# A change to a kernel

A Trainium2 kernel in raw Bass. Each change is traced through the code before it is run; then its result is given, and at the end why.

## The inputs

The reference program's inputs, by name, type and shape:

~~~text
L0_attn_hidden_states: float32 [4, 512, 512]
L0_attn_attention_mask: int32 [2, 1024]
L0_attn_ln_g: float32 [512]
L0_attn_ln_b: float32 [512]
L0_attn_Wq: float32 [512, 512]
L0_attn_bq: float32 [512]
L0_attn_Wqa: float32 [512, 512]
L0_attn_bqa: float32 [512]
L0_attn_Wk: float32 [512, 512]
L0_attn_bk: float32 [512]
L0_attn_Wka: float32 [512, 512]
L0_attn_bka: float32 [512]
L0_attn_Wv: float32 [512, 512]
L0_attn_bv: float32 [512]
L0_ffn_gate_w: int32 [2048, 512]
L0_ffn_gate_scale: float32 [2048]
L0_ffn_up_w: int32 [2048, 512]
L0_ffn_up_scale: float32 [2048]
L0_ffn_down_w: int32 [512, 2048]
L0_ffn_down_scale: float32 [512]
L1_attn_Wq: float32 [512, 2048]
L1_attn_Wk: float32 [512, 2048]
L1_attn_Wv: float32 [512, 2048]
L1_attn_Wz: float32 [512, 2048]
L1_attn_Wa: float32 [512, 16]
L1_attn_Wb: float32 [512, 16]
L1_attn_conv_q_w: float32 [2048, 4]
L1_attn_conv_k_w: float32 [2048, 4]
L1_attn_conv_v_w: float32 [2048, 4]
L1_attn_norm_w: float32 [2048]
L1_attn_Wout: float32 [2048, 512]
L1_ffn_Wg: float32 [8, 512, 512]
L1_ffn_Wu: float32 [8, 512, 512]
L1_ffn_Wd: float32 [8, 512, 512]
L1_ffn_Wr: float32 [512, 8]
L1_ffn_temperature: float32 [1]
~~~

## The kernel

This version passes the check below. Parts that the changes do not touch are left out, as marked.

~~~python
import math
from contextlib import ExitStack, contextmanager
import numpy as np
import concourse.bass as bass
from concourse import mybir
F32 = mybir.dt.float32
F32R = mybir.dt.float32r
I32 = mybir.dt.int32
ALU = mybir.AluOpType
ACT = mybir.ActivationFunctionType
AX = mybir.AxisListType
P = 128
BATCH, SEQ, HID = 4, 512, 512
TOK = BATCH * SEQ
KC = HID // P
NTT = TOK // P
TPB = SEQ // P
HEADS, HDIM, LAGS = 16, 128, 4
# ... lines 19 to 25 left out
def f32(ap):
    return ap.bitcast(F32)
def product(pe, out, left, right, first=True, last=True):
    n = len(left)
    for k in range(n):
# ... lines 31 to 33 left out
        done = pe.matmul(out, ll, rh, start=False, stop=last and k == n - 1)
    return done
# ... lines 36 to 44 left out
def wait_apart(eng, sem, value):
    eng.wait_ge(sem, value)
    if not isinstance(value, int):
        eng.nop(nofuse=True)
class Chain:
    def __init__(self, eng, sem, base=0, apart=False):
        self.eng, self.sem, self.n, self.base, self.apart = eng, sem, 0, base, apart
    def link(self, ins):
        ins.then_inc(self.sem, 1)
# ... lines 54 to 59 left out
class Norm(Part):
    def __init__(self, nc, ctx, name, mem, rows=None, banks=None, normalise=True, rms=None, store=None):
        sem = Sems(nc, name)
        self.mem, self.normalise, self.turn, self.rms, self.store = mem, normalise, banks is not None, rms, store
        self.rows = rows
        self.turned = banks and [b.rearrange("p (k n) -> p k n", n=P) for b in banks]
        small = lambda what, shape: ctx.enter_context(nc.sbuf_tensor(f"{name}_{what}", shape, F32))
        self.stats, self.mv = small("stats", [P, TPB, 6]), small("mv", [P, TPB, 2])
        self.std, self.rstd = small("std", [P, TPB]), small("rstd", [P, TPB])
        if rms:
            self.ms = small("ms", [P, NTT])
            self.saved, self.res, self.ssum = rms
            self.s_ms = sem("ms")
            self.s_root = sem("root")
# ... lines 74 to 78 left out
        self.s_std = sem("std")
        self.s_row = sem("row")
        self.s_xn = sem("xn")
        self.s_turn = sem("turn")
        self.s_hi = sem("hi")
        self.s_lo = sem("lo")
        self.s_store = sem("store")
    def row(self, g, t):
        return self.mem["x_tok"][:, bass.ds((g * TPB + t) * HID, HID)]
    def load(self, sp, g):
        for t in range(TPB):
            sp.dma_start(self.res[t], self.saved[:, bass.ds((g * TPB + t) * HID, HID)]).then_inc(self.s_res, 16)
# ... lines 91 to 93 left out
    def sync(self, sp):
        if self.rms:
            with sp.Fori(1, BATCH) as g:
                wait_apart(sp, self.s_sum, g * TPB)
                self.load(sp, g)
        if self.store is not None:
            with sp.Fori(0, BATCH) as g:
                wait_apart(sp, self.s_row, g * TPB + TPB)
                sp.dma_start(self.store.rearrange("(j p) n -> p j n", p=P)[:, bass.ds(g * TPB, TPB), :],
                             self.mem["x_tok"][:, bass.ds(g * (TPB * HID), TPB * HID)]
                             .rearrange("p (j n) -> p j n", n=HID)).then_inc(self.s_store, 16)
            sp.wait_ge(self.s_store, 16 * BATCH)
    def statistics(self, dve, g):
        if self.rms:
            wait_apart(dve, self.s_res, (g + 1) * (16 * TPB))
            for t in range(TPB):
                dve.scalar_tensor_tensor(self.row(g, t), self.row(g, t), self.ms[:, bass.ds(g * TPB + t, 1)],
                                         self.res[t], op0=ALU.mult, op1=ALU.add).then_inc(self.s_sum, 1)
            wait_apart(dve, self.s_sum, g * TPB + TPB)
        for t in range(TPB):
            dve.bn_stats(self.stats[:, t, :], self.row(g, t)).then_inc(self.s_stat, 1)
        wait_apart(dve, self.s_stat, g * TPB + TPB)
        for t in range(TPB):
# ... lines 117 to 141 stand in the diff
            dve.wait_ge(self.s_ms, 1)
# ... lines 143 to 166 stand in the diff
                           ALU.pow).then_inc(self.s_std, 1)
    def gpsimd(self, pool):
        half = self.mem["minus_half"]
        if self.rms:
            pool.wait_ge(self.s_ms, 2)
            pool.tensor_tensor(self.ms[:, :], self.ms[:, :], half[:, 0:NTT], ALU.pow).then_inc(self.s_root, 1)
        if self.normalise:
            with pool.Fori(0, BATCH) as g:
                self.root(pool, g)
    def scalar(self, act):
        if self.turn:
            with act.Fori(0, BATCH) as g:
                for t in range(TPB):
# ... lines 180 to 185 stand in the diff
                for t in range(TPB):
                    pe.wait_ge(self.s_xn, g * TPB + (t + 1))
                    pe.wait_ge(self.s_lo, g * TPB + (t + 1))
                    for k in range(KC):
                        last = pe.transpose(self.turned[t][:, k, :], self.rows[t][:, k * P:(k + 1) * P],
                                            self.mem["ident"][:, :])
                    last.then_inc(self.s_turn, 1)
            pe.wait_ge(self.s_lo, NTT + TPB)
def gated_units(nc, name, mem, w_gate, w_up, w_down, units, before, name_after, scales=None, expert_weight=None,
                store=None):
    x_tok, xT_hi, xT_lo = mem["x_tok"], mem["xT_hi"], mem["xT_lo"]
    quantised = scales is not None
    with phase(nc) as ctx:
        sem = Sems(nc, name)
        def sb(what, shape, dt=F32):
            return ctx.enter_context(nc.sbuf_tensor(f"{name}_{what}", shape, dt))
        def bank(what):
            return ctx.enter_context(nc.psum_tensor(f"{name}_{what}", [P, 512], F32))
# ... lines 204 to 219 left out
        U = [bank(f"U{r}") for r in range(2)]
        D = [bank(f"D{r}") for r in range(TPB)]
# ... lines 222 to 233 left out
        s_acc = sem("acc")
        spare = [flat[1][m][:, k * HID:(k + 1) * HID] for m in range(3) for k in range(W // HID)]
        spare += [t[:, :] for t in (*gated, *inner)]
        s_ahead = sem("ahead")
        ahead = before(ctx, spare, [w_hi[1][0][:, k * HID:(k + 1) * HID] for k in range(2)],
                       [b[:, :] for b in (*D, *G, *U)])
        after = Norm(nc, ctx, name_after, mem, store=store)
        NB = 2
        CH = FPU * BATCH
# ... lines 243 to 247 left out
        def weight_split_hi(act, pair, u, p):
            for m in range(3):
                if quantised:
                    act.wait_ge(s_deq, u * 3 + (m + 1))
                elif m == 0:
                    act.wait_ge(s_raw[p], pair * 48 + 48)
                act.activation(w_hi[p][m][:, :], flat[p][m], ACT.Copy).then_inc(s_whi, 1)
        with nc.Block() as block:
            @block.sync
            def _(sp):
# ... lines 258 to 260 left out
                def load(u, p):
                    for m, w in enumerate((w_gate, w_up, w_down)):
                        src = w[u, :, :] if isinstance(u, int) else w[bass.ds(u, 1), :, :].rearrange("a p n -> (a p) n")
                        sp.dma_start(raw[p][m][:, :], src).then_inc(s_raw[p], 16)
                for part in ahead:
                    part.early(sp)
                load(0, 0)
                for part in ahead:
                    part.sync(sp)
# ... lines 270 to 275 left out
                after.sync(sp)
            @block.tensor
            def _(pe):
                for part in ahead:
                    part.tensor(pe)
                pe.sem_inc(s_ahead, 1)
                pe.sem_inc(s_d, 2 * TPB)
                def gate_up(u, t, p):
# ... lines 284 to 286 left out
                    for f in range(FPU):
                        r = u * CH + (t * FPU + f)
                        pe.wait_ge(s_h, r + 1)
                        cols = slice(t * SEQ, (t + 1) * SEQ)
                        for m, (out, done) in enumerate(((G, s_g), (U, s_u))):
                            left = [(w_hi[p][m][:, k * UNIT + f * P:k * UNIT + (f + 1) * P],
                                     w_lo[p][m][:, k * UNIT + f * P:k * UNIT + (f + 1) * P]) for k in range(KC)]
                            right = [(xT_hi[:, k, cols], xT_lo[:, k, cols]) for k in range(KC)]
                            product(pe, out[f][:, :], left, right).then_inc(done, 1)
                def down(u, t, p):
                    s = u * BATCH + t
                    pe.wait_ge(s_hlo, s * FPU + 2 + FPU)
                    for tt in range(TPB):
                        pe.wait_ge(s_acc, s * TPB + (tt + 1))
# ... lines 301 to 305 left out
                def body(i, last):
                    steps = [(2 * i + p, t, p) for p in range(2) for t in range(BATCH)]
                    for n, step in enumerate(steps):
                        if n + 1 < len(steps):
                            gate_up(*steps[n + 1])
                        elif not last:
                            gate_up(2 * i + 2, 0, 0)
                        down(*step)
                rotated(pe, lambda: gate_up(0, 0, 0), body)
            @block.scalar
# ... lines 316 to 325 stand in the diff
                        r = u * CH + (t * FPU + f)
                        act.wait_ge(s_g, r + 1)
                        wait_apart(act, s_h, r + 1)
                        if quantised:
                            sc = scale_gate[:, bass.ds(u * FPU + f, 1)]
                            act.activation(gated[f][:, :], G[f][:, :], ACT.Silu, scale=sc).then_inc(s_silu, 1)
# ... lines 332 to 334 left out
                        act.wait_ge(s_d, (u * BATCH + t) * TPB + TPB)
                        act.activation(in_hi[t % 2][:, f, :], inner[f][:, :], ACT.Copy).then_inc(s_hhi, 1)
                def body(i, last):
                    for p in range(2):
                        for t in range(BATCH):
                            step(2 * i + p, t, p)
                            if t == 1 and not (last and p):
                                act.wait_ge(s_d, (2 * i + p) * (BATCH * TPB) + 2 * TPB)
                                weight_split_hi(act, i + p, 2 * i + p + 1, 1 - p)
                rotated(act, lambda: None, body)
            @block.gpsimd
            def _(pool):
                pool.sem_inc(s_hlo, 2)
                def weight_split_lo(u, p):
                    for m in range(3):
                        pool.wait_ge(s_whi, u * 3 + (m + 1))
                        pool.tensor_tensor(w_lo[p][m][:, :], flat[p][m], f32(w_hi[p][m][:, :]),
                                           ALU.subtract).then_inc(s_wlo, 1)
                for part in ahead:
                    part.gpsimd(pool)
                weight_split_lo(0, 0)
                def body(i, last):
                    for p in range(2):
                        for t in range(BATCH):
                            for f in range(FPU):
                                r = (2 * i + p) * CH + (t * FPU + f)
                                pool.wait_ge(s_hhi, r + 1)
                                pool.tensor_tensor(in_lo[t % 2][:, f, :], inner[f][:, :],
# ... lines 363 to 370 stand in the diff
                dve.sem_inc(s_h, NB)
                dve.sem_inc(s_acc, TPB)
                def dequantise(pair, p):
                    dve.wait_ge(s_raw[p], pair * 48 + 48)
                    for m in range(2):
                        dve.tensor_scalar(flat[p][m], raw[p][m][:, :], 128.0, None,
                                          ALU.subtract).then_inc(s_deq, 1)
                    for f in range(FPU):
                        last = dve.scalar_tensor_tensor(flat[p][2][:, f * HID:(f + 1) * HID],
                                                        raw[p][2][:, f * HID:(f + 1) * HID], 128.0,
                                                        scale_down[:, :], op0=ALU.subtract, op1=ALU.mult)
                    last.then_inc(s_deq, 1)
                def inner_chunks(u, t, p):
                    for f in range(FPU):
# ... lines 385 to 388 left out
                        if quantised:
                            ins = dve.scalar_tensor_tensor(inner[f][:, :], U[f][:, :],
                                                           scale_up[:, bass.ds(u * FPU + f, 1)], gated[f][:, :],
                                                           op0=ALU.mult, op1=ALU.mult)
                        else:
                            ins = dve.tensor_tensor(inner[f][:, :], U[f][:, :], gated[f][:, :], ALU.mult)
                        ins.then_inc(s_h, 1)
                def add(u, t, p, e):
                    for tt in range(TPB):
                        s = (u * BATCH + t) * TPB + tt
                        dve.wait_ge(s_d, s + 2 * TPB + 1)
                        dve.wait_ge(s_acc, s + 1)
                        j = t * TPB + tt
                        row = x_tok[:, j * HID:(j + 1) * HID]
                        if expert_weight is None:
                            ins = dve.tensor_tensor(row, D[tt][:, :], row, ALU.add)
                        else:
                            ins = dve.scalar_tensor_tensor(row, D[tt][:, :],
                                                           expert_weight[:, bass.ds(e + j * EXPERTS, 1)], row,
                                                           op0=ALU.mult, op1=ALU.add)
                        ins.then_inc(s_acc, 1)
                if quantised:
                    dve.wait_ge(s_const, 48)
# ... lines 412 to 417 stand in the diff
                        if n + 1 < len(steps):
                            inner_chunks(*steps[n + 1])
                        elif not last:
# ... lines 421 to 430 stand in the diff
        eng.wait_ge(sem, value)
def pooled_attention(nc, mem, x, w, biases):
    x_tok, ident = mem["x_tok"], mem["ident"]
    NAMES = ("q", "qa", "k", "ka", "v")
    SCALE = 1.0 / math.sqrt(HID)
    with phase(nc) as ctx:
        sem = Sems(nc, "pool")
        def sb(what, shape, dt=F32):
            return ctx.enter_context(nc.sbuf_tensor(f"pool_{what}", shape, dt))
# ... lines 440 to 452 left out
        stats, mv = sb("stats", [P, TPB, 6]), sb("mv", [P, TPB, 2])
        var, rstd = sb("var", [P, TPB]), sb("rstd", [P, TPB])
# ... lines 455 to 457 left out
        turned = [ctx.enter_context(nc.psum_tensor(f"pool_turned{j}", [P, TPB, P], F32)) for j in range(2)]
# ... lines 459 to 489 left out
        def place(kind, b, m):
# ... lines 491 to 493 left out
            return n if isinstance(b, int) and b == 0 else FRONT + (b - 1) * SLOT + 2 * KC + n
        def in_slots(eng, prologue, slot):
            prologue()
            with eng.Fori(0, BATCH - 1) as i:
                slot(i, i + 1)
            slot(BATCH - 1, None)
        with nc.Block() as block:
            @block.sync
            def _(sp):
                view = x_tok[:, :].rearrange("p (j n) -> p j n", n=HID)
                def row(b):
                    sp.dma_start(view[:, b * TPB:(b + 1) * TPB, :],
                                 x[b, :, :].rearrange("(j p) n -> p j n", p=P)).then_inc(s_x, 16)
                    sp.wait_ge(s_x, (b + 1) * 16)
# ... lines 508 to 511 left out
                row(0)
                for n in ORDER[1:]:
                    weight(n)
                for b in range(1, BATCH):
                    row(b)
            @block.tensor
            def _(pe):
# ... lines 519 to 529 left out
                def turn(b):
                    pe.wait_ge(s_n1, b * N1 + N1)
                    for k in range(KC):
                        until(pe, s_hf, b * KC + (k - 1))
                        for t in range(TPB):
                            last = pe.transpose(turned[k % 2][:, t, :], xn[:, t, k * P:(k + 1) * P], ident[:, :])
# ... lines 536 to 572 left out
            def _(act):
# ... lines 574 to 578 left out
                def split_hi(n):
                    act.wait_ge(s_raw[n], 16)
                    act.activation(w_hi[n][:, :, :], staging[n][:, :, :], ACT.Copy).then_inc(s_whi, 1)
# ... lines 582 to 584 left out
                def turn(b, first=False):
                    for k in range(KC):
# ... lines 587 to 593 left out
                        act.activation(h_hi[:, k, :], hf[k % 2][:, :], ACT.Copy).then_inc(s_hhi, 1)
                def queries_and_keys(b, first=False):
                    for m in range(KC):
# ... lines 597 to 603 left out
                        act.activation(m_hi[:, m, :], qf[:, m, :], ACT.Copy).then_inc(s_qhi, 1)
# ... lines 605 to 609 left out
                def exponentials(kind, b, column, free_sem, free_value):
                    for m in range(KC):
                        src = bank(kind, b, m)
                        if free_sem is not None:
# ... lines 614 to 616 left out
                def split_mixed(b):
                    for m in range(KC):
                        act.wait_ge(s_p1, b * ROW + (m + 1) * 6)
                        act.wait_ge(s_mm, place("qa", b, KC - 1) + 1)
                        act.activation(m_hi[:, m, :], mixed[:, m, :], ACT.Copy).then_inc(s_mhi, 1)
# ... lines 622 to 642 left out
            def _(pool):
                def weight_lo(at):
                    n = ORDER[at]
                    pool.wait_ge(s_whi, at + 1)
                    pool.tensor_tensor(w_lo[n][:, :, :], staging[n][:, :, :], f32(w_hi[n][:, :, :]),
                                       ALU.subtract).then_inc(s_wlo_p, 1)
                def split_lo(hi_sem, lo_sem, hi, lo, src, b):
                    for m in range(KC):
                        pool.wait_ge(hi_sem, b * KC + (m + 1))
                        pool.tensor_tensor(lo[:, m, :], src(m), f32(hi[:, m, :]), ALU.subtract).then_inc(lo_sem, 1)
                def root(b, steps, n, src, out, done):
                    pool.wait_ge(steps, b * n + 3 * TPB)
                    pool.tensor_tensor(out[:, :], src[:, :], mem["minus_half"][:, 0:TPB], ALU.pow).then_inc(done, 1)
# ... lines 656 to 674 left out
            def _(dve):
                dve.sem_inc(s_p2, 1)
                dve.sem_inc(s_add, 2)
                def row(b, t):
                    return x_tok[:, (b * TPB + t) * HID:(b * TPB + t + 1) * HID] if isinstance(b, int) else \
                        x_tok[:, bass.ds(b * (TPB * HID) + t * HID, HID)]
                def weight_lo(at):
                    n = ORDER[at]
                    dve.wait_ge(s_whi, at + 1)
                    dve.tensor_tensor(w_lo[n][:, :, :], staging[n][:, :, :], f32(w_hi[n][:, :, :]),
                                      ALU.subtract).then_inc(s_wlo_d, 1)
                def first_norm(b, first=False):
                    wait_apart(dve, s_x, b * 16 + 16)
                    at = b * N1
                    for t in range(TPB):
                        dve.bn_stats(stats[:, t, :], row(b, t)).then_inc(s_n1, 1)
                    for t in range(TPB):
                        wait_apart(dve, s_n1, at + (t + 1))
                        dve.bn_aggr(mv[:, t, :], stats[:, t, :]).then_inc(s_n1, 1)
                    for t in range(TPB):
                        dve.wait_ge(s_n1, at + (TPB + t + 1))
                        dve.tensor_scalar(var[:, t:t + 1], mv[:, t, 1:2], LN_EPS, None, ALU.add).then_inc(s_n1, 1)
# ... lines 697 to 699 left out
                    for t in range(TPB):
                        dve.tensor_scalar(xn[:, t, :], row(b, t), mv[:, t, 0:1], rstd[:, t:t + 1],
                                          ALU.subtract, ALU.mult).then_inc(s_n1, 1)
                def pooling(kind, b, m, sem_, at, gain, by, out):
# ... lines 704 to 706 left out
                    chain.link(dve.tensor_tensor_scan(cum[:, :], ones[:, :].to_broadcast([P, SEQ]), e[:, :], 0.0, ALU.mult, ALU.add))
                    chain.link(dve.reciprocal(cum[:, :], cum[:, :]))
                    chain.link(dve.tensor_tensor(e[:, :], e[:, :], cum[:, :], ALU.mult))
                    chain.link(dve.tensor_tensor(e[:, :], e[:, :], gain, ALU.mult))
                    chain.link(dve.tensor_tensor_scan(cum[:, :], ones[:, :].to_broadcast([P, SEQ]), e[:, :], 0.0, ALU.mult, ALU.add))
                    chain.link(dve.tensor_tensor(out, cum[:, :], by, ALU.mult))
# ... lines 713 to 721 left out
                def second_norm(b):
                    at = b * N2
                    for t in range(TPB):
                        dve.wait_ge(s_b, b * TPB + (t + 1))
                        dve.tensor_tensor(row(b, t), row(b, t), back[t % 2][:, :], ALU.add).then_inc(s_add, 1)
                        wait_apart(dve, s_add, b * TPB + (t + 3))
                        dve.bn_stats(stats2[:, t, :], row(b, t)).then_inc(s_n2, 1)
# ... lines 729 to 735 left out
                    for t in range(TPB):
                        dve.tensor_scalar(row(b, t), row(b, t), mv2[:, t, 0:1], rstd2[:, t:t + 1],
                                          ALU.subtract, ALU.mult).then_inc(s_n2, 1)
# ... lines 739 to 746 left out
                def slot(b, nxt):
                    if nxt is not None:
# ... lines 749 to 751 left out
                    if nxt is not None:
                        first_pooling(nxt)
                in_slots(dve, prologue, slot)
class Projection(Part):
    def __init__(self, nc, ctx, name, mem, w, n, by_token, n_tok, parts, plain, banks, by_feature=None):
        sem = Sems(nc, name)
        self.mem, self.w, self.n, self.n_tok = mem, w, n, n_tok
        self.by_token, self.by_feature = by_token, by_feature
        (self.w_hi, self.w_lo), (self.w_f, self.rows) = parts, plain
        self.prod, self.turned = banks
        self.s_w, self.s_hi, self.s_lo = sem("w"), sem("hi"), sem("lo")
# ... lines 763 to 766 left out
        self.s_out = sem("out")
    def early(self, sp):
        sp.dma_start(self.w_f, self.w).then_inc(self.s_w, 16)
    def early_scalar(self, act):
        act.wait_ge(self.s_w, 16)
        act.activation(self.w_hi, self.w_f, ACT.Copy).then_inc(self.s_hi, 1)
    def gpsimd(self, pool):
        pool.wait_ge(self.s_hi, 1)
        pool.tensor_tensor(self.w_lo, self.w_f, f32(self.w_hi), ALU.subtract).then_inc(self.s_lo, 1)
    def sync(self, sp):
        if self.by_feature is not None:
            with sp.Fori(0, BATCH) as b:
                wait_apart(sp, self.s_r, b + 1)
                sp.dma_start(self.by_feature[:, bass.ds(b * SEQ, SEQ)], self.rows[0:self.n, :]).then_inc(self.s_out, 16)
            sp.wait_ge(self.s_out, 16 * BATCH)
    def vector(self, dve):
        n = self.n_tok
        with dve.Fori(0, BATCH) as b:
            wait_apart(dve, self.s_t, b + 1)
# ... lines 786 to 791 stand in the diff
            if b:
                act.wait_ge(self.s_t, b)
                if self.by_feature is not None:
                    act.wait_ge(self.s_out, 16 * b)
            act.activation(self.rows, self.prod, ACT.Copy).then_inc(self.s_r, 1)
    def tensor(self, pe):
        xT_hi, xT_lo = self.mem["xT_hi"], self.mem["xT_lo"]
        pe.wait_ge(self.s_lo, 1)
        for b in range(BATCH):
            cols = slice(b * SEQ, (b + 1) * SEQ)
            if b:
                pe.wait_ge(self.s_r, b)
            product(pe, self.prod, [(self.w_hi[:, k * P:(k + 1) * P], self.w_lo[:, k * P:(k + 1) * P]) for k in range(KC)],
                    [(xT_hi[:, k, cols], xT_lo[:, k, cols]) for k in range(KC)]).then_inc(self.s_p, 1)
# ... lines 806 to 808 left out
            for t in range(TPB):
                last = pe.transpose(self.turned[:, t * P:(t + 1) * P], self.rows[:, t * P:(t + 1) * P],
                                    self.mem["ident"][:, :])
            last.then_inc(self.s_t, 1)
        pe.wait_ge(self.s_c, BATCH)
def lagged_attention(nc, mem, w_heads, w_out, conv, norm_w, tables, band, lag_a, lag_b, saved, before):
    x_tok, xT_hi, xT_lo, ident = mem["x_tok"], mem["xT_hi"], mem["xT_lo"], mem["ident"]
    PAD = LAGS - 1
    BAND = P + PAD
    STEPS = HEADS * BATCH
    CONV = LAGS
    SPLIT_AT = {1: (0, 1), 2: (2, 3), 3: (4,)}
    with phase(nc) as ctx:
        sem = Sems(nc, "lag")
        def sb(what, shape, dt=F32):
            return ctx.enter_context(nc.sbuf_tensor(f"lag_{what}", shape, dt))
        def bank(what, shape=(P, SEQ)):
            return ctx.enter_context(nc.psum_tensor(f"lag_{what}", list(shape), F32))
# ... lines 827 to 850 left out
        ssum = mem["ssum"]
        A, B = bank("A"), bank("B")
        scores = bank("scores", (P, TPB, 256))
        NORM_AT = 160
        VT, O = bank("VT"), bank("O")
        OP = [bank(f"OP{j}") for j in range(2)]
        ahead = before(ctx, [t[:, :] for t in (*swapped, cq, ck, y, cv[0])], [wo_hi[1][:, :], wo_lo[1][:, :]],
# ... lines 858 to 865 stand in the diff
        s_sq, s_sk, s_sv, s_sz = sem("sq"), sem("sk"), sem("sv"), sem("sz")
        s_cqk = sem("cqk")
        s_cv = sem("cv")
        s_swap = [sem(f"swap_{n}") for n in "qk"]
        s_cos = sem("cos")
# ... lines 871 to 884 left out
        s_acc = sem("acc")
        def slots(eng, task):
            def slot(i, c):
                steps = []
                for lag in range(4):
                    ok = not isinstance(i, int) or 0 <= 8 * i + c - lag < STEPS
# ... lines 891 to 899 left out
        class Step:
            def __init__(self, i, c):
                if not isinstance(i, int):
                    self.s, self.head = i * 8 + c, i * 2 + c // BATCH
                else:
                    self.s, self.head = 8 * i + c, 2 * i + c // BATCH
                self.b, self.buf, self.wbuf = c % BATCH, c % 2, (c // BATCH) % 2
                self.known = isinstance(i, int)
            def past(self, eng, sem_, per=1, back=1):
                until(eng, sem_, (self.s - (back - 1)) * per)
            def past_apart(self, eng, sem_):
                self.past(eng, sem_)
                if not self.known:
                    eng.nop(nofuse=True)
            def now(self, eng, sem_, per=1, part=None):
                eng.wait_ge(sem_, self.s * per + (per if part is None else part))
        def next_head(st):
            return not st.known or st.head + 1 < HEADS
        def at(t, col):
            return t[:, bass.ds(col, 1)]
        with nc.Block() as block:
            @block.sync
            def _(sp):
                def load(head):
                    one = slice(head, head + 1) if isinstance(head, int) else bass.ds(head, 1)
                    sp.dma_start(raw[:, :, :, :].rearrange("p a k n -> p (a k n)"),
                                 w_heads[one, :, :].rearrange("a p n -> (a p) n")).then_inc(s_raw, 16)
                    sp.dma_start(raw_out[:, :], w_out[one, :, :].rearrange("a p n -> (a p) n")).then_inc(s_raw, 16)
                for part in ahead:
                    part.early(sp)
                load(0)
# ... lines 931 to 940 stand in the diff
                            wait_apart(sp, s_wlo, f.head * 5 + 5)
                            load(f.head + 1)
                        f.past_apart(sp, s_gate)
                        row = f.head + HEADS
                        src = lag_b[slice(row, row + 1) if isinstance(row, int) else bass.ds(row, 1),
                                    f.b * SEQ:(f.b + 1) * SEQ]
                        sp.dma_start(b_row[:, 0:SEQ], src.to_broadcast([P, SEQ])).then_inc(s_b, 16)
                        for n, c in enumerate((cq, ck)):
                            f.now(sp, s_cqk, 8, 7 + n)
                            if not f.known:
# ... lines 951 to 957 left out
            def _(pe):
                def projection(st, n, out, done):
                    cols = slice(st.b * SEQ, (st.b + 1) * SEQ)
                    product(pe, out[:, :],
                            [(w_hi[st.wbuf][:, n, k, :], w_lo[st.wbuf][:, n, k, :]) for k in range(KC)],
                            [(xT_hi[:, k, cols], xT_lo[:, k, cols]) for k in range(KC)]).then_inc(done, 1)
                def out_projection(st, tiles):
                    for t in tiles:
                        pe.wait_ge(s_acc, st.s * TPB + (t + 1))
# ... lines 967 to 1032 left out
                for part in ahead:
                    part.tensor(pe)
                pe.wait_ge(s_init, 2)
                slots(pe, task)
            @block.scalar
            def _(act):
                def split_hi(head, buf, mats):
                    act.wait_ge(s_raw, head * 32 + 32)
                    for n in mats:
                        if n < 4:
# ... lines 1043 to 1052 stand in the diff
                    if f:
                        for n, (done, src, out) in enumerate(((s_q, A, s_sq), (s_k, B, s_sk))):
                            f.now(act, done)
                            f.past(act, s_cqk, 8, 2)
                            act.activation(act_in[n][f.buf][:, PAD:], src[:, :], ACT.Silu).then_inc(out, 1)
                    if l2:
# ... lines 1059 to 1061 left out
                        for t in range(TPB):
                            last = act.activation(o_tok[:, t, :], O[:, t * HDIM:(t + 1) * HDIM], ACT.Copy,
# ... lines 1064 to 1077 left out
                    if l2:
# ... lines 1079 to 1090 left out
                        act.activation(y_hi[:, :], y[:, :], ACT.Copy).then_inc(s_yhi, 1)
# ... lines 1092 to 1096 left out
                    if l1:
# ... lines 1098 to 1100 left out
                        for t in range(TPB):
                            last = act.activation(values[:, t, :], VT[:, t * P:(t + 1) * P], ACT.Copy,
                                                  scale=rnorm[l1.buf][:, TPB + t:TPB + t + 1])
                        last.then_inc(s_val, 1)
                    if f and f.b and next_head(f):
# ... lines 1106 to 1111 left out
                        split_hi(f.head + 1, 1 - f.wbuf, SPLIT_AT[f.b])
                slots(act, task)
            @block.gpsimd
            def _(pool):
                def split_lo(head, buf, mats):
                    for n in mats:
                        pool.wait_ge(s_whi, head * 5 + (n + 1))
                        if n < 4:
                            pool.tensor_tensor(w_lo[buf][:, n, :, :], raw[:, n, :, :], f32(w_hi[buf][:, n, :, :]),
                                               ALU.subtract).then_inc(s_wlo, 1)
                        else:
                            pool.tensor_tensor(wo_lo[buf][:, :], raw_out[:, :], f32(wo_hi[buf][:, :]),
                                               ALU.subtract).then_inc(s_wlo, 1)
                for part in ahead:
                    part.gpsimd(pool)
                split_lo(0, 0, range(5))
                pool.wait_ge(s_const, 64)
                def task(f, l1, l2, l3):
                    if f:
                        f.past(pool, s_s, 1, 2)
                        for n, (c, out) in enumerate(((cq, rot_q[f.buf][:, 0:SEQ]), (ck, rot_k[f.buf][:, :]))):
                            f.now(pool, s_cqk, 8, 7 + n)
                            pool.tensor_tensor(out, c[:, :], cos_sin[:, 0, :], ALU.mult).then_inc(s_cos, 1)
                    if l2:
                        l2.now(pool, s_yhi)
                        pool.tensor_tensor(y_lo[:, :], y[:, :], f32(y_hi[:, :]), ALU.subtract).then_inc(s_ylo, 1)
                    if l1:
                        l1.now(pool, s_n2)
                        pool.tensor_tensor(rnorm[l1.buf][:, :], norm2[:, :], mem["minus_half"][:, 0:2 * TPB],
                                           ALU.pow).then_inc(s_rn, 1)
                        l1.now(pool, s_p1)
                        pool.tensor_tensor(prob[:, :, :], prob[:, :, :],
                                           band_t[:, :].unsqueeze(1).to_broadcast([P, TPB, BAND]),
# ... lines 1145 to 1156 stand in the diff
                        dve.memset(act_in[n][p][:, 0:PAD], 0.0)
                for p in range(2):
                    dve.memset(rot_q[p][:, SEQ:], 0.0)
# ... lines 1160 to 1167 stand in the diff
                    x = src[:, j:j + SEQ]
                    if j == 0:
                        return dve.tensor_scalar(out, x, wj, None, ALU.mult)
                    return dve.scalar_tensor_tensor(out, x, wj, out, op0=ALU.mult, op1=ALU.add)
                def task(f, l1, l2, l3):
                    if f:
# ... lines 1174 to 1191 left out
                    if l2:
                        l2.now(dve, s_ot)
                        l2.now(dve, s_sz)
                        dve.scalar_tensor_tensor(y[:, :], O[:, :], at(norm_t, l2.head), y[:, :],
                                                 op0=ALU.mult, op1=ALU.mult).then_inc(s_y, 1)
                    if l3:
                        for t in range(TPB):
                            row = x_tok[:, (l3.b * TPB + t) * HID:(l3.b * TPB + t + 1) * HID]
                            dve.wait_ge(s_op, l3.s * TPB + (t + 1))
                            dve.wait_ge(s_acc, l3.s * TPB + (t + 1))
                            dve.tensor_tensor(row, OP[t % 2][:, :], row, ALU.add).then_inc(s_acc, 1)
                    if f:
                        for n, (rot, sw) in enumerate(((rot_q[f.buf][:, 0:SEQ], swapped[0]),
                                                       (rot_k[f.buf][:, :], swapped[1]))):
                            f.now(dve, s_swap[n], 32)
                            dve.tensor_tensor(sw[:, :], sw[:, :], cos_sin[:, 1, :], ALU.mult).then_inc(s_rot, 1)
# ... lines 1208 to 1212 left out
                    if l1:
                        l1.now(dve, s_s)
                        l1.past(dve, s_rn)
                        dve.tensor_scalar(norm2[:, :], scores[:, 0, NORM_AT:NORM_AT + 2 * TPB], 1e-24, None,
                                          ALU.max).then_inc(s_n2, 1)
                        l1.now(dve, s_gate)
# ... lines 1219 to 1224 stand in the diff
    def __init__(self, nc, ctx, logits, temperature, number):
        sem = Sems(nc, "route")
        def small(what, shape):
            return ctx.enter_context(nc.sbuf_tensor(f"route_{what}", shape, F32))[:, :]
        def tile(what):
            return small(what, [P, NTT * EXPERTS]).rearrange("p (j e) -> p j e", e=EXPERTS)
# ... lines 1231 to 1241 left out
    def scalar(self, act):
        act.wait_ge(self.s_t, 1)
        act.activation(self.inh, self.out, ACT.Sigmoid, scale=self.inv_t).then_inc(self.s_inh, 1)
        act.wait_ge(self.s_dist, 1)
        act.activation(self.dist, self.dist, ACT.Abs).then_inc(self.s_exp, 1)
        act.wait_ge(self.s_exp, 1)
        act.activation(self.wz, self.dist, ACT.Exp, scale=-1.0 / 0.1).then_inc(self.s_exp, 1)
        act.activation(self.fb, self.dist, ACT.Exp, scale=-1.0 / 0.3).then_inc(self.s_exp, 1)
    def vector(self, dve):
# ... lines 1251 to 1259 left out
        dve.tensor_scalar(dist, inh, CENTER, None, ALU.subtract).then_inc(self.s_dist, 1)
        step(dve.tensor_scalar(zone, inh, LOWER, None, ALU.is_ge))
        step(dve.scalar_tensor_tensor(zone, inh, UPPER, zone, op0=ALU.is_le, op1=ALU.mult))
        dve.wait_ge(self.s_exp, 3)
        step(dve.tensor_tensor(wz, wz, zone, ALU.mult))
# ... lines 1265 to 1267 left out
        for n in range(2):
            step(dve.tensor_reduce(best, left, AX.X, ALU.max))
            step(dve.tensor_tensor(key, left, over(best), ALU.is_ge))
            step(dve.scalar_tensor_tensor(key, key, -float(E),
                                          self.num.unsqueeze(1).to_broadcast([P, NTT, E]),
                                          op0=ALU.mult, op1=ALU.add))
            step(dve.tensor_reduce(best, key, AX.X, ALU.min))
            step(dve.tensor_tensor(picked, key, over(best), ALU.is_equal))
            if n == 0:
                step(dve.tensor_copy(both, picked))
                step(dve.scalar_tensor_tensor(left, picked, -4.0, left, op0=ALU.mult, op1=ALU.add))
            else:
                step(dve.tensor_tensor(both, both, picked, ALU.add))
        step(dve.tensor_tensor(fb, fb, both, ALU.mult))
# ... lines 1282 to 1284 left out
        step(dve.tensor_tensor(fb, fb, over(total), ALU.mult))
        step(dve.tensor_scalar(some, none, -1.0, 1.0, ALU.mult, ALU.add))
        step(dve.tensor_tensor(wz, wz, over(some), ALU.mult))
        step(dve.tensor_tensor(fb, fb, over(none), ALU.mult))
# ... lines 1289 to 1292 left out
        step(dve.tensor_tensor(out, wz, over(total), ALU.mult))
def program(nc, a, out):
    lag_b = nc.dram_tensor("lag_b_scratch", [2 * HEADS, TOK], F32, kind="Internal").ap()
    saved = nc.dram_tensor("residual_scratch", [P, NTT * HID], F32, kind="Internal").ap()
    with ExitStack() as ctx:
        mem = {}
        for name, shape in (("x_tok", [P, NTT * HID]), ("ident", [P, P]), ("minus_half", [P, NTT])):
            mem[name] = ctx.enter_context(nc.sbuf_tensor(name, shape, F32))
        s_id = ctx.enter_context(nc.semaphore("s_ident"))
        with nc.Block() as block:
            @block.sync
            def _(sp):
                sp.dma_start(mem["ident"][:, :], a["identity"]).then_inc(s_id, 16)
                sp.wait_ge(s_id, 16)
            @block.vector
            def _(dve):
                dve.memset(mem["minus_half"][:, :], -0.5)
        pooled_attention(nc, mem, a["x"], {n: a["w_" + n] for n in ("q", "qa", "k", "ka", "v")}, a["columns"])
        for name in ("xT_hi", "xT_lo"):
            mem[name] = ctx.enter_context(nc.sbuf_tensor(name, [P, KC, TOK], F32R))
        gated_units(nc, "dense", mem, a["dense_gate"], a["dense_up"], a["dense_down"], INNER // UNIT,
                    lambda ctx, plain, parts, banks: [Norm(nc, ctx, "turn0", mem, plain[0:TPB], banks[0:TPB],
                                                            normalise=False)],
                    "norm1",
                    scales=(a["dense_gate_scale"], a["dense_up_scale"], a["dense_down_scale"].to_broadcast([P, HID])))
        with nc.sbuf_tensor("lag_a", [P, NTT * HEADS], F32) as lag_a, nc.sbuf_tensor("ssum", [P, NTT * HEADS], F32) as ssum:
            mem["ssum"] = ssum
            def before_heads(ctx, plain, parts, banks):
                return [Norm(nc, ctx, "turn1", mem, plain[0:TPB], banks[0:TPB], normalise=False),
                        Projection(nc, ctx, "factors", mem, a["head_factors"], 2 * HEADS, lag_a[:, :], HEADS,
                                   parts, plain[TPB:], banks[TPB:], by_feature=lag_b)]
            lagged_attention(nc, mem, a["head_weights"], a["head_out"], a["conv"], a["head_norm"], a["rotation"],
                             a["band"], lag_a[:, :], lag_b, saved, before_heads)
            with nc.sbuf_tensor("expert_weight", [P, NTT * EXPERTS], F32) as expert_weight:
                def before_experts(ctx, plain, parts, banks):
                    return [Norm(nc, ctx, "norm2", mem, plain[0:TPB], banks[0:TPB], rms=(saved, plain[-TPB:], ssum[:, :])),
# ... lines 1329 to 1393 left out
~~~

## The check

Each version is built for the chip and then run in the instruction-level simulator with its race detector on. The run must end, and the outputs must be finite and agree with the reference within bounds. A version can fail by a data race, a semaphore race, a deadlock, NaN or inf, wrong values, a read of memory that it has not written, or a refusal by the build. The simulator fills memory that was never written with NaN and refuses most reads of bytes that still belong to an earlier tile. The race detector takes semaphore waits and drains, with what follows from them, as order. Queue order serves between TensorE's matmuls and transposes, except in the row-tile case below; on another engine it does not order a compute instruction's write after an earlier compute instruction's read, whatever the distance. It also counts as data races, when nothing orders them, two engines on one PSUM bank and 32-partition quadrant, reads included; two matmuls from different row tiles of one tiling mode into one bank and quadrant; and two Pool instructions in which different Q7 cores both read or both write the same 16 partitions, the cores being counted from each operand's start partition. A wait on an engine's compute instruction covers its earlier compute instructions. Most reads of SBUF or PSUM bytes last written under another tensor's name are refused, padding included.

## Change 1, to the kernel above

~~~diff
--- before.py
+++ after.py
@@ -117,25 +117,16 @@
             dve.bn_aggr(self.mv[:, t, :], self.stats[:, t, :]).then_inc(self.s_aggr, 1)
         wait_apart(dve, self.s_aggr, g * TPB + TPB)
         dve.tensor_scalar(self.std[:, :], self.mv[:, :, 1], LN_EPS, None, ALU.add).then_inc(self.s_var, 1)
-    def normalised(self, dve, g):
+    def normalised(self, dve, g, t, out):
+        return dve.tensor_scalar(out, self.row(g, t), self.mv[:, t, 0:1], self.rstd[:, t:t + 1],
+                                 ALU.subtract, ALU.mult)
+    def put(self, dve, g, t):
         if self.normalise:
-            wait_apart(dve, self.s_std, g + 1)
-        outs = [(self.row, self.s_row)] if self.normalise else []
-        if self.turn:
-            if not isinstance(g, int) or g:
-                wait_apart(dve, self.s_lo, g * TPB + TPB)
-            outs.insert(0, (lambda g, t: self.rows[t], self.s_xn))
-        for out, done in outs:
-            for t in range(TPB):
-                if self.normalise:
-                    ins = dve.tensor_scalar(out(g, t), self.row(g, t), self.mv[:, t, 0:1], self.rstd[:, t:t + 1],
-                                            ALU.subtract, ALU.mult)
-                else:
-                    ins = dve.tensor_copy(out(g, t), self.row(g, t))
-                ins.then_inc(done, 1)
+            self.normalised(dve, g, t, self.rows[t]).then_inc(self.s_xn, 1)
+        else:
+            dve.tensor_copy(self.rows[t], self.row(g, t)).then_inc(self.s_xn, 1)
     def vector(self, dve):
-        if self.turn:
-            dve.sem_inc(self.s_lo, TPB)
+        dve.sem_inc(self.s_lo, TPB)
         if self.rms:
             dve.tensor_reduce(self.ms[:, :], self.ssum.rearrange("p (j h) -> p j h", h=HEADS), AX.X,
                               ALU.add).then_inc(self.s_ms, 1)
@@ -143,24 +134,33 @@
             dve.tensor_scalar(self.ms[:, :], self.ms[:, :], 1.0 / (HEADS * HDIM), RMS_EPS,
                               ALU.mult, ALU.add).then_inc(self.s_ms, 1)
             dve.wait_ge(self.s_root, 1)
-        def group(g, last):
-            self.normalised(dve, g)
-            if not last and self.normalise:
-                self.statistics(dve, g + 1)
-            if self.turn:
-                for t in range(TPB):
-                    wait_apart(dve, self.s_hi, g * TPB + (t + 1))
-                    cols = bass.ds((g * TPB + t) * P, P)
-                    dve.tensor_tensor(self.mem["xT_lo"][:, :, cols], self.turned[t],
-                                      f32(self.mem["xT_hi"][:, :, cols]), ALU.subtract).then_inc(self.s_lo, 1)
+        def remainder(g, t):
+            wait_apart(dve, self.s_hi, g * TPB + (t + 1))
+            cols = bass.ds((g * TPB + t) * P, P)
+            dve.tensor_tensor(self.mem["xT_lo"][:, :, cols], self.turned[t],
+                              f32(self.mem["xT_hi"][:, :, cols]), ALU.subtract).then_inc(self.s_lo, 1)
         if self.normalise:
             self.statistics(dve, 0)
+            dve.wait_ge(self.s_std, 1)
+        for t in range(TPB):
+            self.put(dve, 0, t)
         with dve.Fori(0, BATCH - 1) as g:
-            group(g, False)
-        group(BATCH - 1, True)
+            if self.normalise:
+                self.statistics(dve, g + 1)
+            for t in range(TPB):
+                remainder(g, t)
+                if self.normalise:
+                    if t == 0:
+                        dve.wait_ge(self.s_std, g + 2)
+                    wait_apart(dve, self.s_row, g * TPB + (t + 1))
+                self.put(dve, g + 1, t)
+        for t in range(TPB):
+            remainder(BATCH - 1, t)
     def rows_done(self, dve, g):
         self.statistics(dve, g)
-        self.normalised(dve, g)
+        dve.wait_ge(self.s_std, g + 1)
+        for t in range(TPB):
+            self.normalised(dve, g, t, self.row(g, t)).then_inc(self.s_row, 1)
     def root(self, pool, g):
         wait_apart(pool, self.s_var, g + 1)
         pool.tensor_tensor(self.rstd[:, :], self.std[:, :], self.mem["minus_half"][:, 0:TPB],
@@ -180,6 +180,8 @@
                     wait_apart(act, self.s_turn, g * TPB + (t + 1))
                     cols = bass.ds((g * TPB + t) * P, P)
                     act.activation(self.mem["xT_hi"][:, :, cols], self.turned[t], ACT.Copy).then_inc(self.s_hi, 1)
+                    if self.normalise:
+                        act.activation(self.row(g, t), self.rows[t], ACT.Copy).then_inc(self.s_row, 1)
     def tensor(self, pe):
         if self.turn:
             with pe.Fori(0, BATCH) as g:
@@ -316,10 +318,11 @@
             def _(act):
                 if quantised:
                     act.wait_ge(s_const, 48)
-                weight_split_hi(act, 0, 0, 0)
+                ahead[0].scalar(act)
                 for part in ahead:
                     part.early_scalar(act)
-                for part in ahead:
+                weight_split_hi(act, 0, 0, 0)
+                for part in ahead[1:]:
                     part.scalar(act)
                 def step(u, t, p):
                     for f in range(FPU):
@@ -363,8 +366,10 @@
                                                    f32(in_hi[t % 2][:, f, :]), ALU.subtract).then_inc(s_hlo, 1)
                             if t == 1 and not (last and p):
                                 weight_split_lo(2 * i + p + 1, 1 - p)
-                            if last and p:
-                                after.root(pool, t)
+                            if last and p and t:
+                                after.root(pool, t - 1)
+                    if last:
+                        after.root(pool, BATCH - 1)
                 rotated(pool, lambda: None, body)
             @block.vector
             def _(dve):
@@ -412,6 +417,9 @@
                     dequantise(0, 0)
                 for part in ahead:
                     part.vector(dve)
+                def rows_done(u, t):
+                    dve.wait_ge(s_acc, (u * BATCH + t) * TPB + 2 * TPB)
+                    after.rows_done(dve, t)
                 def body(i, last):
                     steps = [(2 * i + p, t, p) for p in range(2) for t in range(BATCH)]
                     for n, (u, t, p) in enumerate(steps):
@@ -421,10 +429,11 @@
                             inner_chunks(2 * i + 2, 0, 0)
                         if quantised and t == 0 and not (last and p):
                             dequantise(i + p, 1 - p)
+                        if last and p and t:
+                            rows_done(u, t - 1)
                         add(u, t, p, i)
-                        if last and p:
-                            dve.wait_ge(s_acc, (u * BATCH + t) * TPB + 2 * TPB)
-                            after.rows_done(dve, t)
+                    if last:
+                        rows_done(u, BATCH - 1)
                 rotated(dve, lambda: inner_chunks(0, 0, 0), body)
 def until(eng, sem, value):
     if not isinstance(value, int) or value > 0:
@@ -786,6 +795,8 @@
             dve.tensor_copy(self.by_token[:, bass.ds(b * (TPB * n), TPB * n)].rearrange("p (t n) -> p t n", n=n),
                             self.turned.rearrange("p (t n) -> p t n", n=P)[:, :, 0:n]).then_inc(self.s_c, 1)
         dve.wait_ge(self.s_c, BATCH)
+        if self.by_feature is not None:
+            dve.wait_ge(self.s_out, 16 * BATCH)
     def scalar(self, act):
         for b in range(BATCH):
             act.wait_ge(self.s_p, b + 1)
@@ -858,8 +869,8 @@
                        [t[:, :] for t in (VT, O, *OP, A, B)])
         s_const = sem("const")
         s_init = sem("init")
-        s_rows = sem("rows")
         s_save = sem("save")
+        s_zero = sem("zero")
         s_raw = sem("raw")
         s_whi, s_wlo = sem("whi"), sem("wlo")
         s_q, s_k, s_v, s_z = sem("q"), sem("k"), sem("v"), sem("z")
@@ -931,10 +942,9 @@
                 for t, src in ((cos_sin[:, :, :].rearrange("p a n -> p (a n)"), tables), (band_t[:, :], band),
                                (conv_t[:, :], conv), (norm_t[:, :], norm_w)):
                     sp.dma_start(t, src).then_inc(s_const, 16)
+                sp.dma_start(saved, x_tok[:, :]).then_inc(s_save, 16)
                 for part in ahead:
                     part.sync(sp)
-                sp.wait_ge(s_rows, 1)
-                sp.dma_start(saved, x_tok[:, :]).then_inc(s_save, 16)
                 def task(f, l1, l2, l3):
                     if f:
                         if f.b == 0 and next_head(f):
@@ -1043,10 +1053,11 @@
                             act.activation(w_hi[buf][:, n, :, :], raw[:, n, :, :], ACT.Copy).then_inc(s_whi, 1)
                         else:
                             act.activation(wo_hi[buf][:, :], raw_out[:, :], ACT.Copy).then_inc(s_whi, 1)
-                split_hi(0, 0, range(5))
+                ahead[0].scalar(act)
                 for part in ahead:
                     part.early_scalar(act)
-                for part in ahead:
+                split_hi(0, 0, range(5))
+                for part in ahead[1:]:
                     part.scalar(act)
                 act.wait_ge(s_init, 2)
                 def task(f, l1, l2, l3):
@@ -1145,12 +1156,14 @@
                                            ALU.mult).then_inc(s_p2, 1)
                     if f and f.b and next_head(f):
                         split_lo(f.head + 1, 1 - f.wbuf, SPLIT_AT[f.b])
+                    if f and f.known and f.s == 1:
+                        pool.wait_ge(s_save, 16)
+                        pool.memset(x_tok[:, :], 0.0).then_inc(s_zero, 1)
                 slots(pool, task)
             @block.vector
             def _(dve):
                 for part in ahead:
                     part.vector(dve)
-                dve.sem_inc(s_rows, 1)
                 dve.sem_inc(s_acc, 2)
                 for n in range(3):
                     for p in range(2):
@@ -1160,8 +1173,6 @@
                 dve.memset(b_row[:, SEQ:], 0.0)
                 dve.memset(ones[:, :], 1.0).then_inc(s_init, 1)
                 dve.tensor_scalar(lag_a, lag_a, 0.5, None, ALU.mult).then_inc(s_init, 1)
-                dve.wait_ge(s_save, 16)
-                dve.memset(x_tok[:, :], 0.0)
                 dve.wait_ge(s_const, 64)
                 def tap(n, st, src, out, j):
                     wj = at(conv_t, st.head * (3 * LAGS) + (n * LAGS + j))
@@ -1219,6 +1230,8 @@
                         l1.past(dve, s_o)
                         dve.scalar_tensor_tensor(prob[:, :, :], gate[:, :, :], 1.0, scores[:, :, 0:BAND],
                                                  op0=ALU.add, op1=ALU.mult).then_inc(s_p1, 1)
+                    if f and f.known and f.s == 2:
+                        dve.wait_ge(s_zero, 1)
                 slots(dve, task)
 class Route(Part):
     CENTER, LOWER, UPPER = 1.0 / math.e, 0.5 - math.log(4.0 / 3.0), 0.5
~~~

### Trace

1. Hunks in order.
- `Norm.normalised` becomes one instruction; new `put` writes `rows[t]` (`s_xn`); `s_lo` is pre-incremented unconditionally.
- `Norm.vector` interleaves `remainder(g, t)` with `put(g + 1, t)`, waiting on `s_std` and `s_row`; `rows_done` waits `s_std` and writes `row(g, t)`.
- `Norm.scalar`: ACT copies `rows[t]` into `row(g, t)`, `s_row`.
- `gated_units` ACT: `ahead[0].scalar` moves to the front, `weight_split_hi` after `early_scalar`.
- Pool `after.root` is one step later; DVE `rows_done` is one step later.
- `Projection.vector` gains a wait on `s_out`.
- Lagged: `s_rows` goes, `s_zero` comes; the DMA to `saved` moves ahead of `part.sync`; ACT is reordered as above.
- Pool clears `x_tok` at slot 1; DVE waits for `s_zero` at slot 2; DVE's own memset and `s_save` wait go.

2. Does `put(g+1, t)` overwrite `rows[t]` while it is read? Readers are PE's transposes and ACT's new copy. `remainder(g, t)` waits `s_hi` at 4g+t+1; ACT raises it only after `s_turn` 4g+t+1, which follows PE's last transpose of that tile. For ACT's copy, `wait_apart(dve, self.s_row, g * TPB + (t + 1))` asks 1 at g=0,t=0, 8 at g=1,t=3, and 12 at g=2,t=3; ACT gives one per tile in that order. Both readers are ordered. Without normalisation there is no ACT copy and `s_hi` suffices.

3. Does ACT write `row(g, t)` while DVE still reads it? The reader is the `put` that gave `s_xn` 4g+t+1; PE waits for it, then gives `s_turn`, then ACT. `bn_stats` came earlier on DVE and is covered too. The ACT source is the same normalised data in `rows[t]`, so the value is right.

4. `mv`, `stats`, `std`, `rstd` are single buffers. `statistics(g + 1)` writes `mv` after `put(g, t)` read it on the same engine, where queue order does not serve. Between them stands `wait_apart(dve, self.s_stat, ...)` on `bn_stats` issued after those puts; a wait on an instruction covers earlier ones. `std` was read by Pool's root g, whose `s_std` g+1 DVE has already waited for. `rstd` is rewritten by Pool only after `s_var` g+2, given by DVE after that `s_stat` wait. The new put then needs root number g+2, exactly `dve.wait_ge(self.s_std, g + 2)`. Trips g=0,1,2 ask 2,3,4; four roots exist.

5. Transposed banks: PE waits `s_lo` 4g+t+1 with 4 given up front, so group 1 tile 0 asks 5, the first remainder. ACT and DVE take one bank in turn through `s_hi`. The new ACT copy touches SBUF only. No bank is shared at once.

6. Last group: ACT's copy of tile 3 comes after its `s_hi` 16, so `s_lo` 20 does not cover it. Can a later writer of `rows[3]` or a later user of `x_tok` race with it? `rows[3]` is a slice of `flat[1]`, which for unquantised experts may be loaded by SP (lines 270 to 275 are left out). The normalising Norm with a turn is `norm2`; the printed `before_experts` continues into left-out lines. A following `Projection.tensor` waits on `s_lo`, which needs ACT's `early_scalar`, now issued after `ahead[0].scalar`, and on `s_r`; those cover the copy before `pe.sem_inc(s_ahead, 1)`. That expert Projection is unseen but `Route` needs its logits. For `x_tok`, `add` waits on `s_d`, which follows ACT's later `s_hhi` through Pool and PE. `turn0` and `turn1` make no such copy.

7. ACT order and deadlock: `ahead[0].scalar` needs `s_turn`, which needs PE's first part, DVE's put and, when normalising, Pool's root. Pool does `part.gpsimd` for the Norm before Projection's wait on ACT's `s_hi`. DVE's `dequantise(0, 0)` needs only DMAs. The rms loads sit on SP: `early`, then `load(g)` on `s_sum` 4g, which DVE supplies in `statistics(g - 1)`. Pool's `weight_split_lo` waits for `s_whi` after the parts. Nothing among these asks ACT for `weight_split_hi` first. No cycle.

8. The shifted norm: at last step t=1 DVE does `inner_chunks` for t=2, then `rows_done(u, 0)`, then `add`. The wait is `(u*4+0)*4+8`; with 4 pre-added, it means adds through step 0 done. Then DVE blocks on `s_std` 1. Pool gives root 0 after its t=1 low parts, which need `s_hhi` of step 1: DVE's inner for step 1 is done, and ACT's wait `s_d` s*4+4 with 8 pre-added needs only down of s-2, whose adds are past. At t=3 the same holds: root 2 needs step 3's inner, issued in step 2. Root 3 and `rows_done(u, 3)` follow the loops, with `u` the last step's value. Counts of `s_std` run 1 to 4. `rows_done` touches rows of t-1 and `add` touches t, disjoint. The SP store waits on `s_row` 4g+4, supplied in order.

9. The removed `s_rows`/`s_save` chain once made DVE wait until Projection's row DMAs had ended. `cv[0]` is `plain[5]`, read by the `by_feature` DMA, and DVE later overwrites it. `dve.wait_ge(self.s_out, 16 * BATCH)` supplies the wait. SP's reading of `lag_b` still follows `part.sync`, which waits 64. SP now reaches tasks without `s_rows`: its `b_row` write covers `0:SEQ` while the memset covers `SEQ:`, and the swap DMAs wait on `s_cqk` from DVE after the parts.

10. `saved` is now copied at once. `x_tok` has only readers then: this DMA and DVE's `tensor_copy` of `turn1`. Pool's memset waits `s_save` 16; its slot 1 also waited `s_cqk` from DVE after all parts, covering those reads. The first `x_tok` add is l3 with s=0, in slot f.s=3; DVE waits `s_zero` at the end of slot 2. `f.known` needs slot 0's i to be an int; the printed test `8 * i + c - lag` on ints and the skip of early lags agree with a peeled start. Pool memset of SBUF fp32 is legal. The x_tok memory is ordered and zeroed before use.

11. New operands: ACT writes SBUF fp32 at a register offset, as its `xT_hi` write does. No tensor is added. The riskiest new access is the ACT write of `row(g, t)` from `rows[t]`; the `s_row` wait before `put(g+1, t)` and the `s_xn` to `s_turn` chain close it. The last tile leans on a Projection in left-out lines. The forecast is a pass.

Verdict before the run: it passes the check (chance of passing: 85 in 100).

### Result

The version passed the check.

## Why change 1 passed

A near version failed with a data race:

~~~text
RaceCondition: Single-core race (core 0)
WRITE(lag_cv0) without proper synchronization with prior op READ(lag_cv0) that updates factors_out to 64, but this WRITE only waited on factors_out >= 48 since its last clear or decrement (16 increments before that are not counted). The prior op is SDMA packets on HWDGE queue of SP (qSPDynamicHW) engines 0,1,2,3,4,5,6,7,8,9,10,11,12,13,14,15 (#49 on engine 0).
[cut]
~~~

From that version to this one:

~~~diff
--- before.py
+++ after.py
@@ -796,4 +796,6 @@
                             self.turned.rearrange("p (t n) -> p t n", n=P)[:, :, 0:n]).then_inc(self.s_c, 1)
         dve.wait_ge(self.s_c, BATCH)
+        if self.by_feature is not None:
+            dve.wait_ge(self.s_out, 16 * BATCH)
     def scalar(self, act):
         for b in range(BATCH):
~~~

The place where it could most easily have broken is `cv[0]`. `before_heads` passes `plain[TPB:]`, which is `y` and `cv[0]`, so `Projection.rows` is `cv[0]`, and four DMAs read it into `by_feature`. The change removes the path that used to order DVE after the last of them. Before, SP finished `part.sync`, with its wait for 64, then waited on `s_rows` and sent the `saved` DMA; DVE waited for `s_save`. Now that DMA is sent before `part.sync`, so its completion says nothing of the row DMAs, and DVE waits for it through Pool, in slot 2.

ACT waits for `16 * b`, at most 48, before its fourth copy. DVE inherits only that through PE's `s_t`. The fourth DMA is left uncovered. The near version's message says exactly this: the write of `lag_cv0` "only waited on factors_out >= 48" after a read that brings `factors_out` to 64. The two versions differ only in `dve.wait_ge(self.s_out, 16 * BATCH)`, guarded by `by_feature`, which asks for 64 before any later DVE write.

The deciding rule is that a compute instruction's write must follow the completion of an earlier DMA read of the same bytes. The check and the message give it; the DMA page of the Trainium skill says that only the full increment shows that a DMA is complete. The near version was not run on a chip.

The trace in hindsight. The forecast was right. Step 9 decided it: it names `cv[0]`, the lost `s_rows`/`s_save` chain and the new wait that replaces it. It does not work out the 48 that would otherwise be inherited; the near version's message supplies that. 

Step 11 ranked ACT's write of `row(g, t)` as the riskiest access, while the only failure shown by a run lies at `cv[0]`. Step 6 leaned on the left-out end of `before_experts`, step 7 on the left-out `early` for the rms loads, and step 10 on the left-out part of `slots`. The pass settles those doubts for the simulator only.

To carry over. When a change removes a semaphore chain between engines, list every DMA whose completion it implied, and check that a later writer of a borrowed buffer still waits for the last increment, here 64 and not the inherited 48.
